# A change to a kernel

A Trainium2 kernel in raw Bass. Each change is traced through the code before it is run; then its result is given, and at the end why.

## The inputs

From the reference program:

~~~python
kernel_name = 'mk_gnn_preln_d1_gnn_r8_c4ee98'
_drawn_inputs = setup_inputs
def setup_inputs(seed: int=0):
    np.random.seed(seed)
    _w = jnp.asarray
    def _rec_inputs():
        import jax
        import jax.numpy as jnp
        _gk = jax.random.key(seed)
        x = -0.000202 + 1 * jax.random.normal(jax.random.fold_in(_gk, 1), (6250, 128), jnp.float32)
        src = jax.random.randint(jax.random.fold_in(_gk, 2), (200000,), 0, 6250, jnp.int32)
        dst = jnp.minimum((6250 * jax.random.uniform(jax.random.fold_in(_gk, 3), (200000,)) ** 2.0).astype(jnp.int32), 49999)
        _o = jnp.argsort(dst, stable=True)
        src = src[_o]
        dst = dst[_o]
        edge_attr_4 = -0.000107899 + 1.00008 * jax.random.normal(jax.random.fold_in(_gk, 11), (200000, 4), jnp.float32)
        edge_attr_8 = jax.random.uniform(jax.random.fold_in(_gk, 12), (200000, 8), jnp.float32, 0.0, 1)
        return (x, src, dst, edge_attr_4, edge_attr_8)
    x, src, dst, edge_attr_4, edge_attr_8 = _rec_inputs()
    def _L0_gnn_setup():
        import jax, jax.numpy as jnp
        import numpy as np
        MUL = 32
        N_NODES = 6250
        N_EDGES = 100000
        R3 = np.sqrt(3.0).astype(np.float32)
        key = jax.random.key(seed)
        ks = jax.random.split(key, 12)
        inp = {}
        inp['node_feats'] = jax.random.normal(ks[0], (N_NODES, 4 * MUL), dtype=jnp.float32)
        inp['edge_attrs'] = jax.random.normal(ks[1], (N_EDGES, 4), dtype=jnp.float32)
        inp['edge_feats'] = jax.random.uniform(ks[2], (N_EDGES, 8), dtype=jnp.float32)
        inp['edge_index'] = jax.random.randint(ks[3], (2, N_EDGES), 0, N_NODES)
        inp['W_up_s'] = jax.random.normal(ks[4], (MUL, MUL), dtype=jnp.float32)
        inp['W_up_v'] = jax.random.normal(ks[5], (MUL, MUL), dtype=jnp.float32)
        inp['A1'] = jax.random.normal(ks[6], (8, 64), dtype=jnp.float32) / np.sqrt(8.0)
        inp['b1'] = jnp.zeros((64,), dtype=jnp.float32)
        inp['A2'] = jax.random.normal(ks[7], (64, 64), dtype=jnp.float32) / np.sqrt(64.0)
        inp['b2'] = jnp.zeros((64,), dtype=jnp.float32)
        inp['A3'] = jax.random.normal(ks[8], (64, 4 * MUL), dtype=jnp.float32) * (10.0 * np.sqrt(6.0 / (64 + 4 * MUL)))
        inp['W_out_s'] = jax.random.normal(ks[9], (2 * MUL, MUL), dtype=jnp.float32)
        inp['W_out_v'] = jax.random.normal(ks[10], (2 * MUL, MUL), dtype=jnp.float32)
        return inp
    _L0_gnn_all = _L0_gnn_setup()
    _L0_gnn_in = {k: v for k, v in _L0_gnn_all.items() if k in ('W_up_s', 'W_up_v', 'A1', 'b1', 'A2', 'b2', 'A3', 'W_out_s', 'W_out_v')}
    del _L0_gnn_all
    return {'x': x, 'src': src, 'dst': dst, 'edge_attr_4': edge_attr_4, 'edge_attr_8': edge_attr_8, 'L0_gnn_W_up_s': _L0_gnn_in['W_up_s'], 'L0_gnn_W_up_v': _L0_gnn_in['W_up_v'], 'L0_gnn_A1': _L0_gnn_in['A1'], 'L0_gnn_b1': _L0_gnn_in['b1'], 'L0_gnn_A2': _L0_gnn_in['A2'], 'L0_gnn_b2': _L0_gnn_in['b2'], 'L0_gnn_A3': _L0_gnn_in['A3'], 'L0_gnn_W_out_s': _L0_gnn_in['W_out_s'], 'L0_gnn_W_out_v': _L0_gnn_in['W_out_v']}
def setup_inputs(seed=0):
    import zlib
    import numpy as np
    out = dict(_drawn_inputs(seed))
    spreads = {'L0_gnn_b1': (0.0, 0.1), 'L0_gnn_b2': (0.0, 0.1)}
    factors = {}
    for name, (base, spread) in spreads.items():
        noise = np.random.default_rng([zlib.crc32(name.encode()), seed]).standard_normal(out[name].shape)
        drawn = base * np.exp(spread * noise) if base else spread * noise
        out[name] = jnp.asarray(drawn.astype(out[name].dtype))
    for name, factor in factors.items():
        out[name] = (out[name] * factor).astype(out[name].dtype)
    return out
~~~

## The kernel

This version passes the check below. Parts that the changes do not touch are left out, as marked.

~~~python
from contextlib import ExitStack
import numpy as np
import concourse.bass as bass
from concourse import mybir
F32, I32 = mybir.dt.float32, mybir.dt.int32
ALU, ACT, AX = mybir.AluOpType, mybir.ActivationFunctionType, mybir.AxisListType
P = 128
MUL = 32
F = 4 * MUL
HID = 64
EF = 8
N_NODES, N_EDGES = 6250, 200000
NT = -(-N_NODES // P)
NPAD = NT * P
CT = 7
NCH = NT // CT
PIECES = [(0, 4), (4, 3)]
GROUP = 2 * P
QT = 4
QUADS = 4
OW = QT
TILES = QT * QUADS
BLOCK = TILES * P
BODY = 4
QB = BODY * QUADS
NB = -(-N_EDGES // (BLOCK * 2)) * 2
NJ = -(-NB // BODY)
NBP = NJ * BODY
LAST_QUADS = (NB - (NJ - 1) * BODY) * QUADS
LAST_OCTS = LAST_QUADS // 2
RING = 2 * QUADS
HBUF = 2
NW = NB * BLOCK // GROUP
HT = TILES // 2
EPAD = NBP * BLOCK
W = 32
GP = 112
XW = NPAD + W
MAX_ROUNDS = NPAD // W + 1
PICK_SLOT = QT * RING - 1
SINGLE_SLOT = PICK_SLOT + 1
SINGLE_PART = P // BODY
PICKS = QB // RING
PICK_STEPS = 6
PICK_BLOCKS = [NT * c // PICK_STEPS for c in range(PICK_STEPS + 1)]
SLOTS = 2
MSG_SLOTS = 4
HOT_SLOTS = 4
OCTS = QB // 2
CH = 2 * F
WINDOW_LAG = 2 * OW
EPS = 1e-5
MLP_HALF = HT * P // 2
MLP_WEIGHT_LOADS = 2 * 5
OUT_WEIGHT_LOADS = 2 + 3 * 2
OCT_EDGES = 2 * QT * P
LAST_EDGES = N_EDGES - (NJ - 1) * BODY * BLOCK
MSG_CREDIT = RING
SCATTER_CREDIT = MSG_SLOTS
W_CREDIT = RING
SUMS_CREDIT = 2
TURN_CREDIT = 2
OUT_CREDIT = 2
ADD_CREDIT = 2 * OW
SRC_CREDIT = 16
PICKED_CREDIT = 1
HALF_CREDIT = 2
def quad_tiles(p):
    o, half = divmod(p, 2)
    begins = [o * OCT_EDGES + w * GROUP + half * P for w in range(OW)]
    return sum(b < LAST_EDGES for b in begins)
def quad_gathers(p):
    if p == QB - 1:
        return QT - 2
    return QT - 1 if p % RING == RING - 1 else QT
def quad_slot(p):
    return QT * (p % RING) + (1 if p == QB - 1 else 0)
def gnn_layer_kernel(nc, x, xT, src, dst, dst_groups, picks, singles, attr, efT, Wus, Wuv, A1, b1, A2, b2, A3, Wos, Wov, outT):
    table = nc.dram_tensor("node_table", (NPAD, F), F32, kind="Internal").ap()
    starts_dram = nc.dram_tensor("window_starts", (1, NW), F32, kind="Internal").ap()
    spans_dram = nc.dram_tensor("window_spans", (1, NW), F32, kind="Internal").ap()
    ctx = ExitStack()
    with ctx:
        def sb(name, shape, dt=F32):
            return ctx.enter_context(nc.sbuf_tensor(name, shape, dt))
        def pb(name, shape):
            return ctx.enter_context(nc.psum_tensor(name, shape, F32))
        def sem(name):
            return ctx.enter_context(nc.semaphore(name))
        xT_sb = sb("xT_sb", [P, XW])
        center = sb("center", [P, P])
        w_up = sb("w_up", [F, F])
        a1_bd = sb("a1_bd", [2 * EF, 2 * HID])
        a2_bd = sb("a2_bd", [2 * HID, 2 * HID])
        a3_bd = sb("a3_bd", [2 * HID, 2 * F])
        b1_sb = sb("b1_sb", [2 * HID, 1])
        b2_sb = sb("b2_sb", [2 * HID, 1])
# ... lines 98 to 126 left out
        sums_t = sb("sums_t", [P, 2, 2, P])
        h1 = sb("h1", [2 * HID, 2, MLP_HALF])
        h2 = sb("h2", [2 * HID, HBUF, 2, MLP_HALF])
        ef_in = sb("ef_in", [2 * EF, BODY, 2 * MLP_HALF])
        attr_in = sb("attr_in", [P, BODY, TILES * 4])
        dst_in = sb("dst_in", [P, BODY, TILES], I32)
        list_in = sb("list_in", [1, P], I32)
        picks_in = sb("picks_in", [P, P], I32)
        node_i = sb("node_i", [P, NT], I32)
        src_in = sb("src_in", [P, BODY, TILES], I32)
        x_sb = sb("x_sb", [P, NT, F])
        tab_sb = sb("tab_sb", [P, NT, F])
        pick = x_sb
        relu_c = msgs[:].rearrange("p a b c d -> p (a b c d)")[:, 0:2 * CT * P].rearrange("p (b n) -> p b n", b=2)
        dst_g = h2[:].rearrange("p a b c -> p (a b c)")[0:GP, 0:NW // GP * GROUP].bitcast(I32).rearrange("p (g e) -> p g e", e=GROUP)
        ps1 = pb("ps1", [P, 1, 512])
        ps2 = pb("ps2", [P, 1, 512])
        psw = pb("psw", [P, SLOTS, QT, 2, 2, MUL])
        pss = pb("pss", [P, 2, 512])
        psx = pb("psx", [P, 2, 512])
        pst = psx[:, 0, 0:CH]
        pso = psx[:, 0, CH:CH + OW * W]
        iota_ps = psx[:, 1, 0:W]
        node_ps = psx[:, 1, W + HT * W:W + HT * W + NT]
        eq = psx[:, 1, W:W + HT * W].rearrange("p (t w) -> p t w", w=W)
        psc = psw[:].rearrange("p a b c d e -> p a (b c d e)")
        psu = [pss, psx]
        src_first = sem("src_first")
        dst_loaded = sem("dst_loaded")
# ... lines 156 to 159 left out
        mlp_loaded = sem("mlp_loaded")
# ... lines 161 to 179 left out
        round_step = sem("round_step")
        ef_loaded = [sem(f"ef_loaded{b}") for b in range(BODY)]
        attr_loaded = [sem(f"attr_loaded{b}") for b in range(BODY)]
        src_loaded = [sem(f"src_loaded{b}") for b in range(BODY)]
        gathered = [sem(f"gathered{p}") for p in range(QB)]
        src_again = sem("src_again")
        list_loaded = sem("list_loaded")
        singles_claimed = sem("singles_claimed")
        singles_gathered = [sem(f"singles_gathered{b}") for b in range(BODY)]
        picks_loaded = sem("picks_loaded")
        pick_ready = sem("pick_ready")
        pick_used = sem("pick_used")
        picked = sem("picked")
        slots_claimed = sem("slots_claimed")
        l1_done = sem("l1_done")
        h1_ready = sem("h1_ready")
        l2_done = sem("l2_done")
        h2_ready = sem("h2_ready")
        w_ready = sem("w_ready")
        msgs_ready = sem("msgs_ready")
# ... lines 200 to 206 left out
        out_ready = sem("out_ready")
        window_added = sem("window_added")
        out_stored = sem("out_stored")
        round_sems = [round_step, *ef_loaded, *attr_loaded, *src_loaded, *gathered, src_again, list_loaded, singles_claimed, *singles_gathered, picks_loaded, pick_ready, pick_used, picked, slots_claimed, l1_done, h1_ready, l2_done,
                      h2_ready, w_ready, msgs_ready, rel_ready, eq_ready, onehot_ready, scatter_done, sums_copied, sums_turned, turned_copied, out_ready,
                      window_added]
        with nc.Block() as block:
# ... lines 214 to 243 left out
            def _(pool):
# ... lines 245 to 254 left out
                    pool.tensor_tensor(var_sum[:, n], gap_sq[:, n], m2_sum[:, n], ALU.add).then_inc(stats_step, 1)
                def load_mlp_matrices(g):
                    h = slice(HID * g, HID * (g + 1))
                    pool.dma_start(a1_bd[EF * g:EF * (g + 1), h], A1).then_inc(mlp_loaded, 16)
                    pool.dma_start(a2_bd[h, h], A2).then_inc(mlp_loaded, 16)
                    pool.dma_start(a3_bd[h, F * g:F * (g + 1)], A3).then_inc(mlp_loaded, 16)
                def load_mlp_biases(g):
                    h = slice(HID * g, HID * (g + 1))
                    pool.dma_start(b1_sb[h, :], b1).then_inc(mlp_loaded, 16)
                    pool.dma_start(b2_sb[h, :], b2).then_inc(mlp_loaded, 16)
                pool.memset(w_up[:, :], 0.0).then_inc(weights_zeroed, 1)
                pool.memset(a1_bd[:, :], 0.0).then_inc(weights_zeroed, 1)
                pool.memset(a2_bd[:, :], 0.0).then_inc(weights_zeroed, 1)
                pool.memset(a3_bd[:, :], 0.0).then_inc(weights_zeroed, 1)
# ... lines 269 to 428 left out
        with nc.Fori(0, rounds):
            with nc.Block() as block:
                @block.sync
                def _(sp):
                    def load_ef(j, b):
                        sp.dma_start(ef_in[:, b, :], efT[bass.ds(j * BODY + b, 1), :, :].rearrange("a p n -> (a p) n")
                                     ).then_inc(ef_loaded[b], 16)
                    def load_attr(j, b):
                        n = bass.ds(j * BODY + b, 1)
                        sp.dma_start(attr_in[:, b, :], attr[n, :, :].rearrange("a p n -> (a p) n")).then_inc(attr_loaded[b], 16)
                        sp.dma_start(dst_in[:, b, :], dst[n, :, :].rearrange("a p n -> (a p) n")).then_inc(attr_loaded[b], 16)
                    def load_src(j, b):
                        sp.dma_start(src_in[:, b, :], src[bass.ds(j * BODY + b, 1), :, :].rearrange("a p n -> (a p) n")
                                     ).then_inc(src_loaded[b], 16)
                    def load_list(j):
                        sp.dma_start(list_in[:, :], singles[bass.ds(j, 1), :]).then_inc(list_loaded, 16)
# ... lines 445 to 449 left out
                    def gather_singles(b):
# ... lines 451 to 454 left out
                        for e, node in enumerate(nodes, e0):
                            sp.dma_start(rows[e:e + 1, SINGLE_SLOT, :], table[bass.ds(node, 1), :]
                                         ).then_inc(singles_gathered[b], 16)
                    def load_block(j, b):
                        last_quad = b * QUADS + QUADS - 1
                        sp.wait_ge(gathered[last_quad], j * 16 * quad_gathers(last_quad) + 16 * quad_gathers(last_quad))
                        load_src(j + 1, b)
                        sp.wait_ge(l1_done, j * OCTS + 2 * b + 2)
                        load_ef(j + 1, b)
                        sp.wait_ge(onehot_ready, j * OCTS + 2 * b + 2)
                        load_attr(j + 1, b)
                    def next_picks(j, i):
                        sp.wait_ge(pick_ready, (j * PICKS + i + 2) * PICK_STEPS)
                        load_picks(j * PICKS + i + 2)
                    def load_picks(j):
                        sp.dma_start(picks_in[:, :], picks[bass.ds(j, 1), :].broadcast_to([P, P])).then_inc(picks_loaded, 16)
                    load_list(0)
                    load_picks(0)
                    for b in range(BODY):
                        sp.sem_inc(src_loaded[b], SRC_CREDIT)
                    for b in range(BODY):
                        load_ef(0, b)
                        load_attr(0, b)
                    sp.wait_ge(pick_ready, PICK_STEPS)
                    load_picks(1)
                    sp.wait_ge(table_stored, 16 * NCH * len(PIECES))
                    with sp.Fori(0, NJ - 1) as j:
                        claim_singles(j)
                        for b in range(BODY):
                            gather_singles(b)
                            if b == BODY - 1:
                                load_list(j + 1)
                            if b > 0:
                                load_block(j, b - 1)
                            if b == RING // QUADS:
                                next_picks(j, 0)
                        load_block(j, BODY - 1)
                        next_picks(j, 1)
                    sp.wait_ge(list_loaded, 16 * NJ)
                    sp.wait_ge(picks_loaded, 16 * NJ * PICKS)
                    for b in range(BODY):
                        sp.wait_ge(src_loaded[b], 16 * NJ)
                        sp.wait_ge(ef_loaded[b], 16 * NJ)
                        sp.wait_ge(attr_loaded[b], 32 * NJ)
                    for p in range(QB):
                        sp.wait_ge(gathered[p], (NJ - 1) * 16 * quad_gathers(p) + 16 * quad_tiles(p))
                    for b in range(BODY):
                        sp.dma_start(src_in[:, b, :], src[b, :, :]).then_inc(src_again, 16)
                    sp.wait_ge(src_again, 16 * BODY)
                @block.gpsimd
                def _(pool):
# ... lines 506 to 523 left out
                    for p in range(QB):
                        pool.wait_ge(gathered[p], (NJ - 1) * 16 * quad_gathers(p) + 16 * quad_tiles(p))
                    pool.dma_reset()
                @block.scalar
                def _(act):
                    act.sem_inc(h1_ready, HALF_CREDIT)
                    act.sem_inc(h2_ready, HALF_CREDIT)
                    act.sem_inc(sums_copied, SUMS_CREDIT)
                    act.sem_inc(turned_copied, TURN_CREDIT)
                    def silu_1(j, o):
                        m = j * OCTS + o
                        act.wait_ge(l1_done, m + 1)
                        act.wait_ge(l2_done, m + 1)
                        act.activation(h1[:, o % 2, :], ps1[:, 0, :], ACT.Silu, bias=b1_sb[:, 0:1]).then_inc(h1_ready, 1)
                    def silu_2(j, o):
                        m = j * OCTS + o
                        b, h = divmod(o, 2)
                        act.wait_ge(l2_done, m + 1 + HALF_CREDIT)
                        act.wait_ge(w_ready, j * QB + 2 * o + 2)
                        act.activation(h2[:, b % HBUF, h, :], ps2[:, 0, :], ACT.Silu, bias=b2_sb[:, 0:1]).then_inc(h2_ready, 1)
                    def copy_sums(j, o, picks=True):
                        act.wait_ge(scatter_done, j * QB + 2 * o + 2 + SCATTER_CREDIT)
                        act.wait_ge(sums_turned, j * OCTS + o + 1)
                        k = o % (RING // 2)
                        cols = CH + F if picks and k < PICK_STEPS // 2 else CH
                        if cols > CH:
                            act.wait_ge(picked, (j * PICKS + o // (RING // 2)) * 2 + (1 if k == 2 else 0) + PICKED_CREDIT)
                        act.activation(sums[:, o % 2, 0:cols], pss[:, o % 2, 0:cols], ACT.Copy).then_inc(sums_copied, 1)
                    def copy_turned(j, o):
                        act.wait_ge(sums_turned, j * OCTS + o + 1 + TURN_CREDIT)
                        act.wait_ge(out_ready, j * OCTS + o + 1)
                        act.activation(sums_t[:, o % 2], pst.rearrange("p (k n) -> p k n", k=2),
                                       ACT.Copy).then_inc(turned_copied, 1)
                    def iteration(j, first=False, last=False):
                        for o in range(LAST_OCTS if last else OCTS):
                            ahead = (j, o + 2) if o + 2 < OCTS else (j + 1, o + 2 - OCTS)
                            before = not (first and o == 0)
                            if before:
                                copy_sums(j, o - 1, not last)
                            if not (last and o + 2 >= LAST_OCTS):
                                silu_1(*ahead)
                            if before:
                                copy_turned(j, o - 1)
                            if not (last and o + 2 >= LAST_OCTS):
                                silu_2(*ahead)
                    for o in range(2):
                        silu_1(0, o)
                    for o in range(2):
                        silu_2(0, o)
                    iteration(0, first=True)
                    with act.Fori(1, NJ - 1) as j:
                        iteration(j)
                    iteration(NJ - 1, last=True)
                    copy_sums(NJ - 1, LAST_OCTS - 1, False)
                    copy_turned(NJ - 1, LAST_OCTS - 1)
                @block.vector
                def _(dve):
# ... lines 581 to 598 left out
                    def equal(j, g):
                        dve.wait_ge(rel_ready, j * OCTS + g + 1)
                        dve.tensor_tensor(eq, iota_ps.unsqueeze(1).broadcast_to([P, HT, W]),
                                          rel[:, :].unsqueeze(2).broadcast_to([P, HT, W]),
                                          ALU.is_equal).then_inc(eq_ready, 1)
                    def scale(j, g):
                        b, h = divmod(g, 2)
                        dve.wait_ge(eq_ready, j * OCTS + g + 1)
                        dve.tensor_tensor(
                            onehot[:, g % HOT_SLOTS, :, :, :],
                            eq.unsqueeze(2).broadcast_to([P, HT, 4, W]),
                            attr_in[:, b, h * 4 * HT:(h + 1) * 4 * HT].rearrange("p (t c) -> p t c", c=4)
                            .unsqueeze(3).broadcast_to([P, HT, 4, W]),
                            ALU.mult).then_inc(onehot_ready, 1)
                    def pick_blocks(j, c):
                        if c == 0:
                            dve.wait_ge(picks_loaded, j * 16 + 16)
                        n = slice(PICK_BLOCKS[c], PICK_BLOCKS[c + 1])
                        nt = PICK_BLOCKS[c + 1] - PICK_BLOCKS[c]
                        dve.tensor_tensor(pick[:, n, :], picks_in[:, :].unsqueeze(1).broadcast_to([P, nt, P]),
                                          node_ps[:, n].unsqueeze(2).broadcast_to([P, nt, P]),
                                          ALU.is_equal).then_inc(pick_ready, 1)
                    def place_picked(j, i, n):
                        dve.wait_ge(sums_copied, j * OCTS + i * RING // 2 + 2 + n + SUMS_CREDIT)
                        dve.wait_ge(picked, (j * PICKS + i) * 2 + n + PICKED_CREDIT)
                        so_far = rows[:, PICK_SLOT, :] if n else sums[:, 1, CH:CH + F]
                        dve.tensor_tensor(rows[:, PICK_SLOT, :], so_far, sums[:, 0, CH:CH + F],
                                          ALU.add).then_inc(picked, 1)
                        if n:
                            dve.wait_ge(picked, (j * PICKS + i) * 2 + 2 + PICKED_CREDIT)
                    def messages(j, p, tiles, singles):
                        dve.wait_ge(gathered[p], j * 16 * quad_gathers(p) + 16 * tiles)
                        if singles:
                            for b in range(BODY):
                                dve.wait_ge(singles_gathered[b], j * 16 * SINGLE_PART + 16 * SINGLE_PART)
                        dve.wait_ge(w_ready, j * QB + p + 1 + W_CREDIT)
                        dve.wait_ge(scatter_done, j * QB + p + 1)
                        g = rows[:, quad_slot(p):quad_slot(p) + QT, :].rearrange("p t (c u) -> p t c u", c=4)
                        m = msgs[:, p % MSG_SLOTS].rearrange("p t k (c u) -> p t k c u", c=4)
                        w = psw[:, p % SLOTS]
                        dve.tensor_tensor(m[:, :, :, 0, :], g[:, :, 0, :].unsqueeze(2).broadcast_to([P, QT, 2, MUL]),
                                          w[:, :, :, 0, :], ALU.mult)
                        dve.tensor_tensor(m[:, :, :, 1:4, :],
                                          g[:, :, 1:4, :].unsqueeze(2).broadcast_to([P, QT, 2, 3, MUL]),
                                          w[:, :, :, 1, :].unsqueeze(3).broadcast_to([P, QT, 2, 3, MUL]),
                                          ALU.mult).then_inc(msgs_ready, 1)
                    def add_window(j, n):
                        o, i = divmod(n, OW)
# ... lines 647 to 655 left out
                    def iteration(j, first=False, last=False):
                        for p in range(LAST_QUADS if last else QB):
                            g = p // 2 + 1
                            half, r = divmod(p, RING)
                            ahead = (j + g // OCTS, g % OCTS) if not (last and 2 * g >= LAST_QUADS) else None
                            n = 2 * p - WINDOW_LAG
                            if p % 2 == 0 and not (first and n < 0):
                                for i in range(OW):
                                    add_window(j, n + i)
                            if not last and r in (RING - 3, RING - 1):
                                place_picked(j, half, (r - RING + 3) // 2)
                            messages(j, p, quad_tiles(p) if last else quad_gathers(p), not last and p == QB - 1)
                            if not last and 1 <= r <= PICK_STEPS:
                                dve.wait_ge(pick_used, (j * PICKS + half) * PICK_STEPS + r)
                                pick_blocks(j * PICKS + half + 1, r - 1)
                            if ahead and p % 2 == 0:
                                relative(*ahead)
                                equal(*ahead)
                            elif ahead:
                                scale(*ahead)
                    relative(0, 0)
                    equal(0, 0)
                    scale(0, 0)
                    for c in range(PICK_STEPS):
                        pick_blocks(0, c)
                    iteration(0, first=True)
                    with dve.Fori(1, NJ - 1) as j:
                        iteration(j)
# ... lines 684 to 687 left out
                def _(pe):
                    pe.sem_inc(scatter_done, SCATTER_CREDIT)
                    pe.sem_inc(w_ready, W_CREDIT)
                    pe.sem_inc(l2_done, HALF_CREDIT)
                    pe.sem_inc(sums_turned, TURN_CREDIT)
                    pe.sem_inc(out_ready, OUT_CREDIT)
                    def layer_1(j, o):
                        b, h = divmod(o, 2)
                        pe.wait_ge(ef_loaded[b], j * 16 + 16)
                        pe.wait_ge(h1_ready, j * OCTS + o + HALF_CREDIT)
                        nc.tensor.matmul(ps1[:, 0, :], a1_bd[:, :], ef_in[:, b, h * MLP_HALF:(h + 1) * MLP_HALF],
                                         start=True, stop=True).then_inc(l1_done, 1)
                    def layer_2(j, o):
                        pe.wait_ge(h1_ready, j * OCTS + o + 1 + HALF_CREDIT)
                        pe.wait_ge(h2_ready, j * OCTS + o + HALF_CREDIT)
                        nc.tensor.matmul(ps2[:, 0, :], a2_bd[:, :], h1[:, o % 2, :],
                                         start=True, stop=True).then_inc(l2_done, 1)
                    def layer_3(j, p):
                        o, half = divmod(p, 2)
                        b, h = divmod(o, 2)
                        pe.wait_ge(h2_ready, j * OCTS + o + 1 + HALF_CREDIT)
                        pe.wait_ge(msgs_ready, j * QB + p - 1 + MSG_CREDIT)
                        for i in range(2):
                            last = nc.tensor.matmul(
                                psw[:, p % SLOTS, 2 * i:2 * i + 2].rearrange("p b c d e -> p (b c d e)"),
                                h2[:, b % HBUF, h, (2 * half + i) * P:(2 * half + i + 1) * P], a3_bd[:, :], start=True, stop=True)
                        last.then_inc(w_ready, 1)
                    def scatter(j, p):
                        o, half = divmod(p, 2)
                        pe.wait_ge(msgs_ready, j * QB + p + 1 + MSG_CREDIT)
                        pe.wait_ge(onehot_ready, j * OCTS + o + 1)
                        if half == 0:
                            pe.wait_ge(sums_copied, j * OCTS + o + 1)
                        for c in range(4):
                            for w in range(OW):
                                m = msgs[:, p % MSG_SLOTS, w]
                                acc = pss[W * w:W * (w + 1), o % 2, 0:CH]
                                if c == 0:
                                    moving, to = m[:, 0, :], acc[:, 0:F]
                                else:
                                    moving = m[:, 1, :].rearrange("p (k u) -> p k u", k=4)[:, 0:c + 1:c, :]
                                    to = acc.rearrange("p (k u) -> p k u", k=8)[:, 3 + c:8:4 - c, :]
                                last = nc.tensor.matmul(to, onehot[:, o % HOT_SLOTS, QT * half + w, c, :], moving,
                                                        start=(half == 0 and c == 0), stop=(half == 1 and c == 3),
                                                        skip_group_check=True)
                        last.then_inc(scatter_done, 1)
                    def pick_rows(j, p):
                        i, r = divmod(p, RING)
                        pe.wait_ge(pick_ready, (j * PICKS + i) * PICK_STEPS + r + 1)
                        o = p // 2
                        for t in range(PICK_BLOCKS[r], PICK_BLOCKS[r + 1]):
                            last = nc.tensor.matmul(pss[:, o % 2, CH:CH + F], pick[:, t, :], tab_sb[:, t, :],
                                                    start=False, stop=(r % 2 == 1 and t == PICK_BLOCKS[r + 1] - 1),
                                                    skip_group_check=True)
                        last.then_inc(pick_used, 1)
                    def turn(j, o):
                        pe.wait_ge(sums_copied, j * OCTS + o + 1 + SUMS_CREDIT)
                        pe.wait_ge(window_added, j * 2 * QB + OW * o + ADD_CREDIT)
                        pe.wait_ge(turned_copied, j * OCTS + o + TURN_CREDIT)
                        for k in range(2):
                            last = nc.tensor.transpose(pst[:, k * P:(k + 1) * P], sums[:, o % 2, k * P:(k + 1) * P],
                                                       identity[:, :])
                        last.then_inc(sums_turned, 1)
                    def project(j, o):
                        pe.wait_ge(turned_copied, j * OCTS + o + 1 + TURN_CREDIT)
                        for k in range(2):
                            last = nc.tensor.matmul(pso, w_out[:, k, :], sums_t[:, o % 2, k, :],
                                                    start=(k == 0), stop=(k == 1))
                        last.then_inc(out_ready, 1)
                    def iteration(j, first=False, last=False):
                        for p in range(LAST_QUADS if last else QB):
                            o, half = divmod(p, 2)
                            ahead = (j, o + 2) if o + 2 < OCTS else (j + 1, o + 2 - OCTS)
                            if p + 1 < (LAST_QUADS if last else QB):
                                layer_3(j, p + 1)
                            elif not last:
                                layer_3(j + 1, 0)
                            if half == 1 and not (first and o == 0):
                                project(j, o - 1)
                            if not (last and o + 2 >= LAST_OCTS):
                                (layer_1, layer_2)[half](*ahead)
                            if half == 0 and not (first and o == 0):
                                turn(j, o - 1)
                            if half == 0:
                                scatter(j, p)
                            if not last and p % RING < PICK_STEPS:
                                pick_rows(j, p)
                            if half == 1:
                                scatter(j, p)
                    for o in range(2):
                        layer_1(0, o)
                    for o in range(2):
                        layer_2(0, o)
                    layer_3(0, 0)
                    iteration(0, first=True)
                    with pe.Fori(1, NJ - 1) as j:
# ... lines 784 to 792 left out
            def _(sp):
                sp.dma_start(outT, xT_sb[:, 0:NPAD]).then_inc(out_stored, 16)
                sp.wait_ge(out_stored, 16)
FEATURES = np.concatenate([np.arange(MUL)] + [MUL + 3 * np.arange(MUL) + i for i in range(3)])
WEIGHT_COLUMNS = np.concatenate([MUL * k + np.arange(MUL) for k in (0, 2, 1, 3)])
def kernel(x, src, dst, edge_attr_4, edge_attr_8, L0_gnn_W_up_s, L0_gnn_W_up_v, L0_gnn_A1, L0_gnn_b1, L0_gnn_A2,
# ... lines 799 to 802 left out
    attr, ef = np.asarray(edge_attr_4), np.asarray(edge_attr_8)
    pad = EPAD - N_EDGES
    x_pad = np.pad(x, ((0, NPAD - N_NODES), (0, 0)))
    dst_pad = np.pad(dst, (0, pad), mode="edge")
    octs = lambda a: a.reshape(NBP, OCTS // BODY, OW, 2, P, -1).transpose(0, 1, 3, 2, 4, 5)
# ... lines 808 to 810 left out
    picks = np.stack([by_quad[:, RING - 1, QT - 1], by_quad[:, QB - 1, QT - 2]], axis=1).reshape(NJ * PICKS, P)
    arrays = {
# ... lines 813 to 817 left out
        "dst": tiles(dst_pad),
        "dst_groups": dst_pad[:NB * BLOCK].reshape(GP, NW // GP, GROUP),
        "attr": tiles(np.pad(attr, ((0, pad), (0, 0)))),
        "efT": np.ascontiguousarray(octs(np.pad(ef, ((0, pad), (0, 0)))).reshape(NBP, TILES // 2, 2, P, EF)
                                    .transpose(0, 2, 4, 1, 3).reshape(NBP, 2 * EF, BLOCK // 2)),
        "Wus": np.asarray(L0_gnn_W_up_s),
        "Wuv": np.asarray(L0_gnn_W_up_v),
        "A1": np.asarray(L0_gnn_A1),
# ... lines 826 to 833 left out
    args = {n: nc.dram_tensor(f"in_{n}", a.shape, mybir.dt.from_np(a.dtype), kind="ExternalInput").ap()
            for n, a in arrays.items()}
    outT = nc.dram_tensor("out_T", (F, NPAD), F32, kind="ExternalOutput").ap()
# ... lines 837 to 843 left out
~~~

## The check

Each version is built for the chip and then run in the instruction-level simulator with its race detector on. The run must end, and the outputs must be finite and agree with the reference within bounds. A version can fail by a data race, a semaphore race, a deadlock, NaN or inf, wrong values, a read of memory that it has not written, or a refusal by the build. The simulator fills memory that was never written with NaN and refuses most reads of bytes that still belong to an earlier tile.

## Change 1, to the kernel above

~~~diff
--- before.py
+++ after.py
@@ -28,6 +28,7 @@
 NBP = NJ * BODY
 LAST_QUADS = (NB - (NJ - 1) * BODY) * QUADS
 LAST_OCTS = LAST_QUADS // 2
+LAST_BLOCKS = LAST_QUADS // QUADS
 RING = 2 * QUADS
 HBUF = 2
 NW = NB * BLOCK // GROUP
@@ -51,7 +52,8 @@
 WINDOW_LAG = 2 * OW
 EPS = 1e-5
 MLP_HALF = HT * P // 2
-MLP_WEIGHT_LOADS = 2 * 5
+EF_ROWS = 48
+MLP_WEIGHT_LOADS = 2 * 6
 OUT_WEIGHT_LOADS = 2 + 3 * 2
 OCT_EDGES = 2 * QT * P
 LAST_EDGES = N_EDGES - (NJ - 1) * BODY * BLOCK
@@ -64,7 +66,7 @@
 ADD_CREDIT = 2 * OW
 SRC_CREDIT = 16
 PICKED_CREDIT = 1
-HALF_CREDIT = 2
+PAIR_CREDIT = 1
 def quad_tiles(p):
     o, half = divmod(p, 2)
     begins = [o * OCT_EDGES + w * GROUP + half * P for w in range(OW)]
@@ -90,7 +92,7 @@
         xT_sb = sb("xT_sb", [P, XW])
         center = sb("center", [P, P])
         w_up = sb("w_up", [F, F])
-        a1_bd = sb("a1_bd", [2 * EF, 2 * HID])
+        a1_bd = sb("a1_bd", [EF_ROWS, 2 * HID])
         a2_bd = sb("a2_bd", [2 * HID, 2 * HID])
         a3_bd = sb("a3_bd", [2 * HID, 2 * F])
         b1_sb = sb("b1_sb", [2 * HID, 1])
@@ -127,11 +129,11 @@
         sums_t = sb("sums_t", [P, 2, 2, P])
         h1 = sb("h1", [2 * HID, 2, MLP_HALF])
         h2 = sb("h2", [2 * HID, HBUF, 2, MLP_HALF])
-        ef_in = sb("ef_in", [2 * EF, BODY, 2 * MLP_HALF])
+        ef_in = sb("ef_in", [EF_ROWS, BODY, MLP_HALF])
         attr_in = sb("attr_in", [P, BODY, TILES * 4])
         dst_in = sb("dst_in", [P, BODY, TILES], I32)
         list_in = sb("list_in", [1, P], I32)
-        picks_in = sb("picks_in", [P, P], I32)
+        picks_in = sb("picks_in", [P, 2, P], I32)
         node_i = sb("node_i", [P, NT], I32)
         src_in = sb("src_in", [P, BODY, TILES], I32)
         x_sb = sb("x_sb", [P, NT, F])
@@ -139,9 +141,9 @@
         pick = x_sb
         relu_c = msgs[:].rearrange("p a b c d -> p (a b c d)")[:, 0:2 * CT * P].rearrange("p (b n) -> p b n", b=2)
         dst_g = h2[:].rearrange("p a b c -> p (a b c)")[0:GP, 0:NW // GP * GROUP].bitcast(I32).rearrange("p (g e) -> p g e", e=GROUP)
-        ps1 = pb("ps1", [P, 1, 512])
-        ps2 = pb("ps2", [P, 1, 512])
-        psw = pb("psw", [P, SLOTS, QT, 2, 2, MUL])
+        ps_mlp = pb("ps_mlp", [P, 2, MLP_HALF])
+        psw = pb("psw", [P, 2, 512])
+        edge_w = psw[:].rearrange("p a b -> p (a b)")[:, QT * F // 2:QT * F // 2 + QT * F]
         pss = pb("pss", [P, 2, 512])
         psx = pb("psx", [P, 2, 512])
         pst = psx[:, 0, 0:CH]
@@ -149,7 +151,7 @@
         iota_ps = psx[:, 1, 0:W]
         node_ps = psx[:, 1, W + HT * W:W + HT * W + NT]
         eq = psx[:, 1, W:W + HT * W].rearrange("p (t w) -> p t w", w=W)
-        psc = psw[:].rearrange("p a b c d e -> p a (b c d e)")
+        psc = psw
         psu = [pss, psx]
         src_first = sem("src_first")
         dst_loaded = sem("dst_loaded")
@@ -193,6 +195,7 @@
         slots_claimed = sem("slots_claimed")
         l1_done = sem("l1_done")
         h1_ready = sem("h1_ready")
+        l2_begun = sem("l2_begun")
         l2_done = sem("l2_done")
         h2_ready = sem("h2_ready")
         w_ready = sem("w_ready")
@@ -207,7 +210,7 @@
         out_ready = sem("out_ready")
         window_added = sem("window_added")
         out_stored = sem("out_stored")
-        round_sems = [round_step, *ef_loaded, *attr_loaded, *src_loaded, *gathered, src_again, list_loaded, singles_claimed, *singles_gathered, picks_loaded, pick_ready, pick_used, picked, slots_claimed, l1_done, h1_ready, l2_done,
+        round_sems = [round_step, *ef_loaded, *attr_loaded, *src_loaded, *gathered, src_again, list_loaded, singles_claimed, *singles_gathered, picks_loaded, pick_ready, pick_used, picked, slots_claimed, l1_done, h1_ready, l2_begun, l2_done,
                       h2_ready, w_ready, msgs_ready, rel_ready, eq_ready, onehot_ready, scatter_done, sums_copied, sums_turned, turned_copied, out_ready,
                       window_added]
         with nc.Block() as block:
@@ -255,7 +258,8 @@
                     pool.tensor_tensor(var_sum[:, n], gap_sq[:, n], m2_sum[:, n], ALU.add).then_inc(stats_step, 1)
                 def load_mlp_matrices(g):
                     h = slice(HID * g, HID * (g + 1))
-                    pool.dma_start(a1_bd[EF * g:EF * (g + 1), h], A1).then_inc(mlp_loaded, 16)
+                    for r in (0, 32):
+                        pool.dma_start(a1_bd[r + EF * g:r + EF * (g + 1), h], A1).then_inc(mlp_loaded, 16)
                     pool.dma_start(a2_bd[h, h], A2).then_inc(mlp_loaded, 16)
                     pool.dma_start(a3_bd[h, F * g:F * (g + 1)], A3).then_inc(mlp_loaded, 16)
                 def load_mlp_biases(g):
@@ -459,24 +463,24 @@
                         last_quad = b * QUADS + QUADS - 1
                         sp.wait_ge(gathered[last_quad], j * 16 * quad_gathers(last_quad) + 16 * quad_gathers(last_quad))
                         load_src(j + 1, b)
-                        sp.wait_ge(l1_done, j * OCTS + 2 * b + 2)
+                        sp.wait_ge(l1_done, j * BODY + b + 1)
                         load_ef(j + 1, b)
                         sp.wait_ge(onehot_ready, j * OCTS + 2 * b + 2)
                         load_attr(j + 1, b)
                     def next_picks(j, i):
-                        sp.wait_ge(pick_ready, (j * PICKS + i + 2) * PICK_STEPS)
-                        load_picks(j * PICKS + i + 2)
-                    def load_picks(j):
-                        sp.dma_start(picks_in[:, :], picks[bass.ds(j, 1), :].broadcast_to([P, P])).then_inc(picks_loaded, 16)
+                        sp.wait_ge(pick_ready, (j * PICKS + i + 1) * PICK_STEPS + 1)
+                        load_picks(j * PICKS + i + 2, i)
+                    def load_picks(j, i):
+                        sp.dma_start(picks_in[:, i, :], picks[bass.ds(j, 1), :].broadcast_to([P, P])).then_inc(picks_loaded, 16)
                     load_list(0)
-                    load_picks(0)
+                    load_picks(0, 0)
                     for b in range(BODY):
                         sp.sem_inc(src_loaded[b], SRC_CREDIT)
                     for b in range(BODY):
                         load_ef(0, b)
                         load_attr(0, b)
-                    sp.wait_ge(pick_ready, PICK_STEPS)
-                    load_picks(1)
+                    sp.wait_ge(picks_loaded, 16)
+                    load_picks(1, 1)
                     sp.wait_ge(table_stored, 16 * NCH * len(PIECES))
                     with sp.Fori(0, NJ - 1) as j:
                         claim_singles(j)
@@ -486,10 +490,9 @@
                                 load_list(j + 1)
                             if b > 0:
                                 load_block(j, b - 1)
-                            if b == RING // QUADS:
-                                next_picks(j, 0)
+                            if b % 2 == 1:
+                                next_picks(j, b // 2)
                         load_block(j, BODY - 1)
-                        next_picks(j, 1)
                     sp.wait_ge(list_loaded, 16 * NJ)
                     sp.wait_ge(picks_loaded, 16 * NJ * PICKS)
                     for b in range(BODY):
@@ -526,21 +529,17 @@
                     pool.dma_reset()
                 @block.scalar
                 def _(act):
-                    act.sem_inc(h1_ready, HALF_CREDIT)
-                    act.sem_inc(h2_ready, HALF_CREDIT)
+                    act.sem_inc(h2_ready, PAIR_CREDIT)
                     act.sem_inc(sums_copied, SUMS_CREDIT)
                     act.sem_inc(turned_copied, TURN_CREDIT)
-                    def silu_1(j, o):
-                        m = j * OCTS + o
-                        act.wait_ge(l1_done, m + 1)
-                        act.wait_ge(l2_done, m + 1)
-                        act.activation(h1[:, o % 2, :], ps1[:, 0, :], ACT.Silu, bias=b1_sb[:, 0:1]).then_inc(h1_ready, 1)
-                    def silu_2(j, o):
-                        m = j * OCTS + o
-                        b, h = divmod(o, 2)
-                        act.wait_ge(l2_done, m + 1 + HALF_CREDIT)
-                        act.wait_ge(w_ready, j * QB + 2 * o + 2)
-                        act.activation(h2[:, b % HBUF, h, :], ps2[:, 0, :], ACT.Silu, bias=b2_sb[:, 0:1]).then_inc(h2_ready, 1)
+                    def silu_1(j, b):
+                        act.wait_ge(l1_done, j * BODY + b + 1)
+                        act.wait_ge(l2_done, j * BODY + b + PAIR_CREDIT)
+                        act.activation(h1[:, :, :], ps_mlp[:, :, :], ACT.Silu, bias=b1_sb[:, 0:1]).then_inc(h1_ready, 1)
+                    def silu_2(j, b):
+                        act.wait_ge(l2_done, j * BODY + b + 1 + PAIR_CREDIT)
+                        act.wait_ge(w_ready, j * QB + QUADS * b + QUADS)
+                        act.activation(h2[:, b % HBUF, :, :], ps_mlp[:, :, :], ACT.Silu, bias=b2_sb[:, 0:1]).then_inc(h2_ready, 1)
                     def copy_sums(j, o, picks=True):
                         act.wait_ge(scatter_done, j * QB + 2 * o + 2 + SCATTER_CREDIT)
                         act.wait_ge(sums_turned, j * OCTS + o + 1)
@@ -555,21 +554,21 @@
                         act.activation(sums_t[:, o % 2], pst.rearrange("p (k n) -> p k n", k=2),
                                        ACT.Copy).then_inc(turned_copied, 1)
                     def iteration(j, first=False, last=False):
-                        for o in range(LAST_OCTS if last else OCTS):
-                            ahead = (j, o + 2) if o + 2 < OCTS else (j + 1, o + 2 - OCTS)
+                        for o in range(OCTS):
+                            b, h = divmod(o, 2)
+                            ahead = (j, b + 1) if b + 1 < BODY else (j + 1, 0)
+                            mlp = h == 0 and not (last and b + 1 >= LAST_BLOCKS)
                             before = not (first and o == 0)
                             if before:
                                 copy_sums(j, o - 1, not last)
-                            if not (last and o + 2 >= LAST_OCTS):
+                            if mlp:
                                 silu_1(*ahead)
                             if before:
                                 copy_turned(j, o - 1)
-                            if not (last and o + 2 >= LAST_OCTS):
+                            if mlp:
                                 silu_2(*ahead)
-                    for o in range(2):
-                        silu_1(0, o)
-                    for o in range(2):
-                        silu_2(0, o)
+                    silu_1(0, 0)
+                    silu_2(0, 0)
                     iteration(0, first=True)
                     with act.Fori(1, NJ - 1) as j:
                         iteration(j)
@@ -610,12 +609,12 @@
                             attr_in[:, b, h * 4 * HT:(h + 1) * 4 * HT].rearrange("p (t c) -> p t c", c=4)
                             .unsqueeze(3).broadcast_to([P, HT, 4, W]),
                             ALU.mult).then_inc(onehot_ready, 1)
-                    def pick_blocks(j, c):
+                    def pick_blocks(j, i, c):
                         if c == 0:
                             dve.wait_ge(picks_loaded, j * 16 + 16)
                         n = slice(PICK_BLOCKS[c], PICK_BLOCKS[c + 1])
                         nt = PICK_BLOCKS[c + 1] - PICK_BLOCKS[c]
-                        dve.tensor_tensor(pick[:, n, :], picks_in[:, :].unsqueeze(1).broadcast_to([P, nt, P]),
+                        dve.tensor_tensor(pick[:, n, :], picks_in[:, i, :].unsqueeze(1).broadcast_to([P, nt, P]),
                                           node_ps[:, n].unsqueeze(2).broadcast_to([P, nt, P]),
                                           ALU.is_equal).then_inc(pick_ready, 1)
                     def place_picked(j, i, n):
@@ -635,7 +634,7 @@
                         dve.wait_ge(scatter_done, j * QB + p + 1)
                         g = rows[:, quad_slot(p):quad_slot(p) + QT, :].rearrange("p t (c u) -> p t c u", c=4)
                         m = msgs[:, p % MSG_SLOTS].rearrange("p t k (c u) -> p t k c u", c=4)
-                        w = psw[:, p % SLOTS]
+                        w = edge_w.rearrange("p (t k c u) -> p t k c u", t=QT, k=2, c=2)
                         dve.tensor_tensor(m[:, :, :, 0, :], g[:, :, 0, :].unsqueeze(2).broadcast_to([P, QT, 2, MUL]),
                                           w[:, :, :, 0, :], ALU.mult)
                         dve.tensor_tensor(m[:, :, :, 1:4, :],
@@ -667,7 +666,7 @@
                             messages(j, p, quad_tiles(p) if last else quad_gathers(p), not last and p == QB - 1)
                             if not last and 1 <= r <= PICK_STEPS:
                                 dve.wait_ge(pick_used, (j * PICKS + half) * PICK_STEPS + r)
-                                pick_blocks(j * PICKS + half + 1, r - 1)
+                                pick_blocks(j * PICKS + half + 1, (half + 1) % 2, r - 1)
                             if ahead and p % 2 == 0:
                                 relative(*ahead)
                                 equal(*ahead)
@@ -677,7 +676,7 @@
                     equal(0, 0)
                     scale(0, 0)
                     for c in range(PICK_STEPS):
-                        pick_blocks(0, c)
+                        pick_blocks(0, 0, c)
                     iteration(0, first=True)
                     with dve.Fori(1, NJ - 1) as j:
                         iteration(j)
@@ -688,29 +687,40 @@
                 def _(pe):
                     pe.sem_inc(scatter_done, SCATTER_CREDIT)
                     pe.sem_inc(w_ready, W_CREDIT)
-                    pe.sem_inc(l2_done, HALF_CREDIT)
+                    pe.sem_inc(l2_done, PAIR_CREDIT)
                     pe.sem_inc(sums_turned, TURN_CREDIT)
                     pe.sem_inc(out_ready, OUT_CREDIT)
-                    def layer_1(j, o):
-                        b, h = divmod(o, 2)
+                    def layer_1(j, b):
                         pe.wait_ge(ef_loaded[b], j * 16 + 16)
-                        pe.wait_ge(h1_ready, j * OCTS + o + HALF_CREDIT)
-                        nc.tensor.matmul(ps1[:, 0, :], a1_bd[:, :], ef_in[:, b, h * MLP_HALF:(h + 1) * MLP_HALF],
-                                         start=True, stop=True).then_inc(l1_done, 1)
-                    def layer_2(j, o):
-                        pe.wait_ge(h1_ready, j * OCTS + o + 1 + HALF_CREDIT)
-                        pe.wait_ge(h2_ready, j * OCTS + o + HALF_CREDIT)
-                        nc.tensor.matmul(ps2[:, 0, :], a2_bd[:, :], h1[:, o % 2, :],
-                                         start=True, stop=True).then_inc(l2_done, 1)
+                        pe.wait_ge(h2_ready, j * BODY + b + PAIR_CREDIT)
+                        for h in range(2):
+                            rows_in = slice(32 * h, 32 * h + 2 * EF)
+                            last = nc.tensor.matmul(ps_mlp[:, h, :], a1_bd[rows_in, :], ef_in[rows_in, b, :],
+                                                    start=True, stop=True)
+                        last.then_inc(l1_done, 1)
+                    def layer_2(j, b):
+                        pe.wait_ge(h1_ready, j * BODY + b + 1)
+                        pe.sem_inc(l2_begun, 1)
+                        for h in range(2):
+                            for g in range(2):
+                                hid = slice(HID * g, HID * (g + 1))
+                                to = slice(HID * (g ^ h), HID * (g ^ h) + HID)
+                                last = nc.tensor.matmul(ps_mlp[to, g, :], a2_bd[hid, hid], h1[hid, h, :],
+                                                        start=True, stop=True)
+                        last.then_inc(l2_done, 1)
                     def layer_3(j, p):
                         o, half = divmod(p, 2)
                         b, h = divmod(o, 2)
-                        pe.wait_ge(h2_ready, j * OCTS + o + 1 + HALF_CREDIT)
-                        pe.wait_ge(msgs_ready, j * QB + p - 1 + MSG_CREDIT)
+                        pe.wait_ge(h2_ready, j * BODY + b + 1 + PAIR_CREDIT)
+                        pe.wait_ge(msgs_ready, j * QB + p + MSG_CREDIT)
                         for i in range(2):
-                            last = nc.tensor.matmul(
-                                psw[:, p % SLOTS, 2 * i:2 * i + 2].rearrange("p b c d e -> p (b c d e)"),
-                                h2[:, b % HBUF, h, (2 * half + i) * P:(2 * half + i + 1) * P], a3_bd[:, :], start=True, stop=True)
+                            for g in range(2):
+                                t = 2 * g + i
+                                r = g ^ h
+                                hid = slice(HID * r, HID * (r + 1))
+                                at = (2 * half + i) * P
+                                last = nc.tensor.matmul(edge_w[:, t * F:(t + 1) * F], h2[hid, b % HBUF, g, at:at + P],
+                                                        a3_bd[hid, F * r:F * (r + 1)], start=True, stop=True)
                         last.then_inc(w_ready, 1)
                     def scatter(j, p):
                         o, half = divmod(p, 2)
@@ -757,27 +767,25 @@
                     def iteration(j, first=False, last=False):
                         for p in range(LAST_QUADS if last else QB):
                             o, half = divmod(p, 2)
-                            ahead = (j, o + 2) if o + 2 < OCTS else (j + 1, o + 2 - OCTS)
+                            b, q = divmod(p, QUADS)
+                            ahead = (j, b + 1) if b + 1 < BODY else (j + 1, 0)
+                            if half == 1 and not (first and o == 0):
+                                project(j, o - 1)
+                            if q < 2 and not (last and b + 1 >= LAST_BLOCKS):
+                                (layer_1, layer_2)[q](*ahead)
+                            if half == 0 and not (first and o == 0):
+                                turn(j, o - 1)
+                            if half == 1 and not last and p % RING < PICK_STEPS:
+                                pick_rows(j, p)
                             if p + 1 < (LAST_QUADS if last else QB):
                                 layer_3(j, p + 1)
                             elif not last:
                                 layer_3(j + 1, 0)
-                            if half == 1 and not (first and o == 0):
-                                project(j, o - 1)
-                            if not (last and o + 2 >= LAST_OCTS):
-                                (layer_1, layer_2)[half](*ahead)
-                            if half == 0 and not (first and o == 0):
-                                turn(j, o - 1)
-                            if half == 0:
-                                scatter(j, p)
-                            if not last and p % RING < PICK_STEPS:
+                            scatter(j, p)
+                            if half == 0 and not last and p % RING < PICK_STEPS:
                                 pick_rows(j, p)
-                            if half == 1:
-                                scatter(j, p)
-                    for o in range(2):
-                        layer_1(0, o)
-                    for o in range(2):
-                        layer_2(0, o)
+                    layer_1(0, 0)
+                    layer_2(0, 0)
                     layer_3(0, 0)
                     iteration(0, first=True)
                     with pe.Fori(1, NJ - 1) as j:
@@ -818,8 +826,9 @@
         "dst": tiles(dst_pad),
         "dst_groups": dst_pad[:NB * BLOCK].reshape(GP, NW // GP, GROUP),
         "attr": tiles(np.pad(attr, ((0, pad), (0, 0)))),
-        "efT": np.ascontiguousarray(octs(np.pad(ef, ((0, pad), (0, 0)))).reshape(NBP, TILES // 2, 2, P, EF)
-                                    .transpose(0, 2, 4, 1, 3).reshape(NBP, 2 * EF, BLOCK // 2)),
+        "efT": np.pad(octs(np.pad(ef, ((0, pad), (0, 0)))).reshape(NBP, 2, 2, 2, 2, P, EF)
+                      .transpose(0, 1, 3, 6, 2, 4, 5).reshape(NBP, 2, 2 * EF, MLP_HALF),
+                      ((0, 0), (0, 0), (0, 32 - 2 * EF), (0, 0))).reshape(NBP, 64, MLP_HALF)[:, 0:EF_ROWS].copy(),
         "Wus": np.asarray(L0_gnn_W_up_s),
         "Wuv": np.asarray(L0_gnn_W_up_v),
         "A1": np.asarray(L0_gnn_A1),
~~~

### Trace

1. The diff, in order.
   - Constants: `LAST_BLOCKS`, `EF_ROWS = 48`, `MLP_WEIGHT_LOADS = 2 * 6`, `PAIR_CREDIT = 1` replacing `HALF_CREDIT`.
   - SBUF: `a1_bd` and `ef_in` get 48 partitions; `picks_in` gets two slots.
   - PSUM: `ps1`/`ps2` become `ps_mlp` (2 banks); `psw` is `[P, 2, 512]`, with `edge_w` as a view across its banks; `psc = psw`.
   - Semaphore `l2_begun` is added, also to `round_sems`.
   - Pool: A1 is loaded at rows 0 and 32.
   - Sync: new `l1_done` threshold, two-slot picks.
   - Scalar: `silu_1`/`silu_2` run per block; the `iteration` loop range and ahead logic change.
   - Vector: `pick_blocks` takes a slot; `w` is a view of `edge_w`.
   - Tensor: layers 1 to 3 are rewritten and `iteration` is reordered.
   - Host: `efT` is repacked.

2. Numbers. `BLOCK` = 2048, `NB` = 98, `NJ` = 25, `BODY` = 4, `QB` = 16, `OCTS` = 8. `LAST_QUADS` = (98 − 96)·4 = 8, `LAST_OCTS` = 4, `LAST_BLOCKS` = 2, `MLP_HALF` = 512.

3. PSUM space: `ps_mlp` 2 + `psw` 2 + `pss` 2 + `psx` 2 = 8 banks, the whole memory and no more. `edge_w` is columns 256 to 767: t = 0, 1 in bank 0, t = 2, 3 in bank 1. No matmul output straddles a bank.

4. Do row tiles meet in a bank? Layer 1 uses row starts 0 and 32 into banks h = 0 and 1. Layer 2 uses row half g into bank g, its two writes landing on different partition halves `g ^ h`. Layer 3 has t = 2g + i, so bank g, with one row half r = `g ^ h` per bank for a given p; the next quad waits for the messages. The Trainium skill's PSUM page warns that TensorE writes from different row tiles into one bank can collide; here each concurrent row tile has its own bank. `start=True` clears bits only over the written quadrants, and each of these products is a single matmul.

5. Does the data permutation hold? `efT` is transposed to (oct h, w_hi, EF, half, w_lo, P), so row 32h + 8g + f and column half·256 + i·128 + e. Layer 1 reads rows 32h to 32h + 15, and A1 sits at `r + EF * g` for r = 0 and 32. Hidden group g of oct h is then in `h1[64g.., h]`. Layer 2 moves it to partitions 64(g ^ h), bank g; `silu_2` keeps that place; layer 3 reads `h2[hid, b % HBUF, g, at:at + P]` with r = g ^ h and writes t = 2g + i, the window order. The A2, A3 and bias blocks are equal in both halves. Values agree.

6. Weight loads per g: A1 twice, A2, A3, two biases = 6, twice over = 12, equal to `2 * 6`. The 48 rows of `a1_bd` are memset, and all 48 rows of `ef_in` come from the padded array.

7. MLP handshakes for global block m. Layer 1 waits `h2_ready` ≥ m + 1, credit 1 included: `silu_2` of m − 1 has read `ps_mlp`. `silu_1` waits for layer 1 of m and for layer 2 of m − 1. Layer 2 waits `h1_ready` ≥ m + 1, and `h1_ready` no longer has a credit on either side. `silu_2` waits `w_ready` ≥ 4m + 4; less the credit of 8 that is 4(m − 1) quads, so block m − 2 has left its `h2` slot. For m = 0 and 1 the credit alone suffices. `l2_begun` has no printed wait.

8. Layer 3 of p waits `msgs_ready` ≥ p + 8, so messages p − 1 have read the single `edge_w`; messages p wait `w_ready` ≥ p + 9. The initial `msgs_ready` credit is in left-out lines. The two alternate without overlap.

9. Picks. Set k uses slot k % 2: `(half + 1) % 2` for k = 2j + half + 1, and `next_picks` loads 2j + i + 2 into slot i. Its wait for (2j + i + 1)·6 + 1 means the set 2j + i has been consumed and the load of 2j + i + 1 already waited for, so two picks loads are never in flight on that semaphore. At j = 23, i = 1 the threshold is 289; the total is 6 + 24·12 = 294. This clears.

10. Steady-state order, block at p = 8i. Layer 1 (q = 0), turn, layer 3, scatter; then at p = 8i + 1 project, layer 2. Scalar at the even o: `copy_sums`, `silu_1`, `copy_turned`, `silu_2`. Project needs `copy_turned`, which follows `silu_1`, which needs layer 1, already issued. Layer 3 of the next block at q = 3 needs `silu_2`, fed by layer 2 at q = 1. `sp` waits `l1_done` ≥ 4j + b + 1, the new per-block count. No cycle in a full iteration.

11. Last iteration: do the engines make the same number of trips? Tensor and vector keep `range(LAST_QUADS if last else QB)`, so p = 0..7 and octs 0..3. Scalar had `range(LAST_OCTS if last else OCTS)`; the new line is `for o in range(OCTS):`, and `iteration(NJ - 1, last=True)` is still called. Only `mlp` looks at `last`; `before` does not, so `copy_sums(j, o - 1, not last)` runs for o = 0..7.

12. Values at j = 24. For o = 1..4 the copies are of octs 0..3, which exist. At o = 5, `copy_sums(24, 4, False)` waits `scatter_done` ≥ 24·16 + 2·4 + 2 + 4 = 398. Increments: the credit 4, 24 full iterations of 16, and 8 in the last = 396. Could left-out tensor lines scatter more? A scatter of quad 8 would wait for `msgs_ready` of a message that the vector's printed last loop of eight never makes, and the old scalar code ended with oct 3 by `copy_sums(NJ - 1, LAST_OCTS - 1, False)`. So 398 is not reached, and the scalar engine stops there.

13. Does something else fail earlier? The MLP guard is right: at b = 0 block 1 is computed, at b ≥ 1 none on either engine, so no stray activation precedes the stall. Oct 3's copy and turned copy at o = 4 depend on the tensor engine's tail, which is left out; even if they pass, o = 5 does not. The scalar engine thus never reaches the end of its block, and the round cannot finish. It is a wait on a fixed count, independent of schedule.

14. Weighing: the layouts, banks, credits and picks slots all closed. The one fault is the scalar loop's lost `LAST_OCTS` bound, certain on every schedule and met in the first round at j = 24. The forecast is a hang.

Verdict before the run: it deadlocks (chance of passing: 3 in 100).

### Result

The version deadlocked.

~~~text
DeadlockException: Deadlock detected!
simulate(): machine quiescent with 5 timeline(s) still parked — deadlock:
  Core 0: PL waits for DVE, DVE waits for PL.
  The program has branches, so an instruction said to be still to come may never run.
  Core 0: PL is stuck at I-5584 (EventSemaphore): barrier_Pool_Activation_PE_DVE_SP_gather (Sem96) is 3 and must be >= 4. DVE I-5579 (Drain, just after kernel.py:654) adds 1 on each pass of its loop, and DVE is stuck in that loop at I-5580; 11 more instructions would add to it.
  Core 0: DVE is stuck at I-5580 (EventSemaphore, just after kernel.py:654): barrier_Pool_Activation_PE_DVE_SP_release (Sem97) is 0 and must be >= 1. PL I-5585 (EventSemaphore, just before kernel.py:798) would add 4, but comes 1 instruction after I-5584, where PL is stuck; 2 more instructions would add to it.
  Core 0: SP is stuck at I-5582 (EventSemaphore, just after kernel.py:505): barrier_Pool_Activation_PE_DVE_SP_release (Sem97) is 0 and must be >= 1. PL I-5585 (EventSemaphore, just before kernel.py:798) would add 4, but comes 1 instruction after I-5584, where PL is stuck; 2 more instructions would add to it.
  Core 0: ACT is stuck at I-2380 (EventSemaphore, just before kernel.py:550): scatter_done (Sem190) is 396 and must be >= 398. PE I-3970 (EventSemaphore) adds 4 on each pass of its loop, and PE is stuck in that loop at I-5578; 40 more instructions would add to it.
  ... the rest is left out
~~~

## Trying a fix

Steps 11 and 12 found this fault. The message's ACT line shows `scatter_done` at 396 where 398 is needed, the wait of `copy_sums(24, 4, False)`. The other engines' lines show the barrier behind it. The scalar loop needs its `LAST_OCTS` bound again.

~~~diff
--- before.py
+++ after.py
@@ -555,5 +555,5 @@
                                        ACT.Copy).then_inc(turned_copied, 1)
                     def iteration(j, first=False, last=False):
-                        for o in range(OCTS):
+                        for o in range(LAST_OCTS if last else OCTS):
                             b, h = divmod(o, 2)
                             ahead = (j, b + 1) if b + 1 < BODY else (j + 1, 0)
~~~

With octs 0 to 3 in the last trip, the loop's last copy is of oct 2 and the tail copies oct 3, whose wait is 384 + 8 + 4 = 396, the total reached. The block-wise silu guard still runs only block 1. No space or credit changes. What remains is a risk in values or in a race after the stall; the weight layout and handshakes recount cleanly, so a pass is likely. Chance of passing: 91 in 100.

The patched version passed the check.

The pass confirms that the restored bound cures the fault: the scalar engine now makes four oct passes in the last iteration, as the tensor and vector engines do, and the printed calls after its loop finish oct 3. The patch gives up no part of the change and adds no order. One input set passed in the simulator; the patched version was not run on a chip. No other printed last loop lacks its bound.

## Why change 1 failed

A wait needs at least its count of increments to be made, credits included. This rule comes from the code. Before the change, `range(LAST_OCTS if last else OCTS)` kept the scalar copies to the octs that the tensor engine scatters. A chip would hang too (not run), since the debugging page of the Trainium skill names unsatisfiable semaphore waits as a cause of hangs.

The trace in hindsight. The trace's forecast was right, and steps 11 and 12 decided it.

Step 10 is false in "block at p = 8i": `divmod(p, QUADS)` with `QUADS` = 4 starts a block at every p = 4b. The argument survives, as q is used correctly.

Step 11 says "Only `mlp` looks at `last`", which holds for the guards alone: `copy_sums` is passed `not last`, though that does not bound the loop.

Step 13 is false in that oct 3's "copy" depends on the left-out tail. `copy_sums(24, 3)` needs `scatter_done` 396, which the printed increments reach, and `sums_turned` 196 against 2 + 192 + 3 = 197 from printed turns. Only its turned copy, needing 198, requires one more turn.

That the scalar engine got past o = 4 settles the doubt about the tail. The patched version's pass bears out, for this check, the banks, layouts, handshakes and picks of steps 3 to 9.

To carry over. When loops on several engines are rewritten together, compare each engine's trip count in the shortened last iteration, and compare the largest wait threshold with the total of increments, credits included; a guard on one call in the loop does not bound the others.
